# A change to a kernel

A Trainium2 kernel in raw Bass. Each change is traced through the code before it is run; then its result is given, and at the end why.

## The inputs

From the reference program:

~~~python
kernel_name = 'mk_perceiver_d2_seqx_r8_4ee57b'
~~~

The reference program's inputs, by name, type and shape:

~~~text
x: float32 [16, 64, 256]
ctx_512: float32 [16, 128, 64]
L0_xattn_Wq: float32 [2048, 256]
L0_xattn_w_kc_q: float32 [16, 128, 192]
L0_xattn_w_kc_kv: float32 [16, 128, 64]
L0_xattn_W_qr: float32 [16, 192, 64]
L0_xattn_W_kr: float32 [16, 64, 64]
L0_xattn_Wo: float32 [256, 2048]
L0_attn_c_attn_w: float32 [256, 768]
L0_attn_c_attn_b: float32 [768]
L0_attn_c_proj_w: float32 [256, 256]
L0_attn_c_proj_b: float32 [256]
L0_attn_cam_gate: float32 [128]
L0_attn_cam_w0: float32 [1]
L0_attn_cam_w1: float32 [1]
L0_ffn_w_gate: float32 [1024, 256]
L0_ffn_w_up: float32 [1024, 256]
L0_ffn_w_down: float32 [256, 1024]
L0_ffn_ln_weight: float32 [1024]
L1_xattn_Wq: float32 [2048, 256]
L1_xattn_w_kc_q: float32 [16, 128, 192]
L1_xattn_w_kc_kv: float32 [16, 128, 64]
L1_xattn_W_qr: float32 [16, 192, 64]
L1_xattn_W_kr: float32 [16, 64, 64]
L1_xattn_Wo: float32 [256, 2048]
L1_attn_W_Q: float32 [16, 256, 128]
L1_attn_b_Q: float32 [16, 128]
L1_attn_W_K: float32 [16, 256, 128]
L1_attn_b_K: float32 [16, 128]
L1_attn_W_V: float32 [16, 256, 128]
L1_attn_b_V: float32 [16, 128]
L1_attn_W_O: float32 [16, 128, 256]
L1_attn_b_O: float32 [256]
L1_ffn_w_gating: float32 [2, 256, 1024]
L1_ffn_w_linear: float32 [1024, 256]
~~~

## The kernel

This version passes the check below. Parts that the changes do not touch are left out, as marked.

~~~python
from contextlib import ExitStack
import numpy as np
import concourse.bass as bass
from concourse import mybir
ALU = mybir.AluOpType
ACT = mybir.ActivationFunctionType
AX = mybir.AxisListType
F32 = mybir.dt.float32
F16 = mybir.dt.float16
BF16 = mybir.dt.bfloat16
F8 = mybir.dt.float8e4
P = 128
B, S, D = 16, 64, 256
L, DC, DCQ, R, K = 128, 64, 192, 64, 128
H = 16
PAIRS = H // 2
TILES = B * S // P
CC = D // P
TH = TILES // 2
BH = B // 2
# ... lines 21 to 31 left out
def wait(eng, sem, value):
    if isinstance(value, int) and value <= 0:
        return
    eng.wait_ge(sem, value)
# ... lines 36 to 38 left out
def accumulate(nc, out, factors):
    last = len(factors) - 1
    for n, (lhs, rhs) in enumerate(factors):
        mm = nc.tensor.matmul(out, lhs, rhs, start=(n == 0), stop=(n == last))
    return mm
def split_factors(hi, lo, other_hi, other_lo):
    return [(hi, other_hi), (hi, other_lo), (lo, other_hi)]
def normalise_steps(nc, g, tag, first_bank=6, store=None, groups=((0, TH), (TH, TILES))):
    m = g.m
    moments_done, rstd_done = g.sem(f"{tag}_moments"), g.sem(f"{tag}_rstd")
    normed, turned = g.sem(f"{tag}_normed"), g.sem(f"{tag}_turned")
# ... lines 50 to 61 left out
        rows = slice(*groups[q])
# ... lines 63 to 66 left out
        rows = slice(*groups[q])
# ... lines 68 to 118 left out
def rotate_keys_steps(nc, g, own):
# ... lines 120 to 142 left out
    bank = [g.bank[k][:] for k in (6, 7)]
# ... lines 144 to 162 left out
    keys = Fields()
    keys.sync, keys.gpsimd, keys.tensor, keys.scalar, keys.vector = sync, gpsimd, tensor, scalar, vector
# ... lines 165 to 173 left out
def latent_query_steps(nc, g, tag, done, first_bank, products=1):
    m = g.m
    hi_done, lo_done = g.sem(f"{tag}_q_hi"), g.sem(f"{tag}_q_lo")
    HD = P // 2
# ... lines 178 to 183 left out
    def low(dve, n, u, half):
        dve.wait_ge(hi_done, 2 * (2 * n + half) + 2)
        src = g.bank[first_bank + half][:].rearrange("p (b s) -> p b s", b=BH)
        for e in range(2):
            at = (slice(half * BH, (half + 1) * BH), 2 * n + e)
# ... lines 189 to 193 left out
def prepare_attention_weights(nc, g, own):
    m, a = g.m, g.a
    raw = own.enter_context(nc.sbuf_tensor("raw_attn", [P, CC, 3 * D], F32))
# ... lines 197 to 243 left out
        after(nc.gpsimd.tensor_tensor(out=inverse[:], in0=m.ffn_mean[:], in1=minus_one[:], op=ALU.pow))
# ... lines 245 to 253 left out
def cross_project_plain(nc, g):
    m, a = g.m, g.a
    Q2 = DCQ // 2
    with ExitStack() as own:
        def sb(name, shape, dt):
            return own.enter_context(nc.sbuf_tensor(name, shape, dt))
# ... lines 260 to 277 left out
        LOADS = 6
        KEY_GROUPS = {1: (0, 1), PAIRS - 2: (2, 3)}
        prep = prepare_attention_weights(nc, g, own)
        keys = rotate_keys_steps(nc, g, own)
# ... lines 282 to 310 left out
        def _(pe):
# ... lines 312 to 341 left out
            def project(n, u, half):
# ... lines 343 to 346 left out
                factors = []
                for c in range(CC):
                    xs = [x[:, c, half * TH:(half + 1) * TH, :] for x in (m.xt_hi, m.xt_lo)]
# ... lines 350 to 428 left out
def cross_attention(nc, g, tag, ahead=None):
    m = g.m
    HP = PAIRS // 2
    with ExitStack() as own:
        def sb(name, shape, dt):
            return own.enter_context(nc.sbuf_tensor(f"{tag}_{name}", shape, dt))
        probs = [sb(f"probs{u}", [P, PAIRS, L], F32) for u in range(2)]
        probs_t = [sb(f"probs_t{u}", [P, PAIRS, P], F32) for u in range(2)]
        keys = [sb(f"keys{u}", [P, DC], F32) for u in range(2)]
# ... lines 438 to 444 left out
        turned, turn_kept = g.sem(f"{tag}_turned"), g.sem(f"{tag}_turn_kept")
        keys_kept = g.sem(f"{tag}_keys")
        mixed, mix_high, mix_kept = g.sem(f"{tag}_mixed"), g.sem(f"{tag}_mix_high"), g.sem(f"{tag}_mix_kept")
# ... lines 448 to 451 left out
        turn_bank = [g.bank[k][:].rearrange("p (n l) -> p n l", n=HP) for k in (2, 3)]
        mix_bank, out_bank = g.bank[4][:], g.bank[5][:, 0:D]
        mix_view = mix_bank.rearrange("p (n s) -> p n s", n=PAIRS)
# ... lines 455 to 459 left out
        def tile_loop(eng, step, after=lambda i: None):
# ... lines 461 to 470 left out
        def _(pe):
# ... lines 472 to 478 left out
            def score(j, u):
                for q in range(2):
                    wait(pe, exped, 2 * j + q - 3)
                    for n in range(HP):
                        at = 2 * (q * HP + n)
# ... lines 484 to 487 left out
            def mix(b, u):
# ... lines 489 to 495 left out
            def output(t, u, v):
# ... lines 497 to 499 left out
                for n in range(u * HP, (u + 1) * HP):
                    hi, lo = (c[v][:, n, :, :].rearrange("p b s -> p (b s)") for c in (ctx_hi, ctx_lo))
                    factors = split_factors(hi, lo, m.out_hi[:, n, :], m.out_lo[:, n, :])
# ... lines 503 to 549 left out
        def _(pool):
            def step(i, v, head, middle, tail):
                if not head:
                    return
                for u in range(2):
# ... lines 555 to 557 left out
                    for q in range(2):
                        at = slice(q * HP, (q + 1) * HP)
# ... lines 560 to 569 left out
        def _(dve):
            def invert(j, u, q):
                at = slice(q * HP, (q + 1) * HP)
# ... lines 573 to 575 left out
            def step(i, v, head, middle, tail):
                for u in range(2):
                    j, b = 2 * i + u, 2 * i + u - 2
                    for q in range(2):
                        if middle:
                            at = slice(q * HP, (q + 1) * HP)
# ... lines 582 to 586 left out
                    if head:
                        for q in range(2):
                            at = slice(q * HP, (q + 1) * HP)
# ... lines 590 to 611 left out
def self_attention_cam(nc, g, ln):
    m = g.m
    SCALE = 1.0 / float(np.sqrt(D // H))
    with ExitStack() as own:
        def sb(name, shape, dt=F32):
            return own.enter_context(nc.sbuf_tensor(f"sa_{name}", shape, dt))
# ... lines 618 to 621 left out
        probs_t = [sb(f"probs_t{w}", [P, P]) for w in range(2)]
# ... lines 623 to 628 left out
        qk_done, v_done = g.sem("sa_qk_done"), g.sem("sa_v_done")
        qk_kept, v_kept = g.sem("sa_qk_kept"), g.sem("sa_v_kept")
# ... lines 631 to 635 left out
        turned = [g.sem(f"sa_turned{w}") for w in range(2)]
        turn_kept = [g.sem(f"sa_turn_kept{w}") for w in range(2)]
        cam_done, cam_tanh, cam_kept = g.sem("sa_cam_done"), g.sem("sa_cam_tanh"), g.sem("sa_cam_kept")
        mixed, mix_kept = g.sem("sa_mixed"), g.sem("sa_mix_kept")
# ... lines 640 to 642 left out
        v_bank, out_bank = g.bank[1][:, 0:D], g.bank[5][:, 0:D]
        score_bank = [g.bank[2][:, w * P:(w + 1) * P] for w in range(2)]
        turn_bank = [g.bank[3][:, 0:P], g.bank[6][:, 0:P]]
        cam_bank = g.bank[4][:, 0:P]
        mix_bank = g.bank[7][:, 0:D].rearrange("p (c n) -> p c n", c=CC)
# ... lines 648 to 670 left out
        def _(pe):
# ... lines 672 to 675 left out
            def project_qk(i):
                wait(pe, qk_kept, i)
                for k in range(4):
                    factors = []
# ... lines 680 to 684 left out
            def project_v(i):
                wait(pe, v_kept, i)
                factors = []
# ... lines 688 to 737 left out
        def _(act):
# ... lines 739 to 742 left out
            def softmax_exp(w, t):
                act.wait_ge(maxed[w], t + 1)
                wait(act, turned[w], t)
                nc.scalar.activation(probs[w][:], masked[w][:], ACT.Exp, bias=neg_max[w][:], scale=-1.0,
                                     accum_out=total[w][:]).then_inc(exped[w], 1)
            def keep_turned(w, t, used):
                act.wait_ge(turned[w], t + 1)
                wait(act, used, t)
                nc.scalar.activation(probs_t[w][:], turn_bank[w], ACT.Copy).then_inc(turn_kept[w], 1)
            def step(i, u, head, tail, ahead):
# ... lines 753 to 770 left out
                if tail:
                    act.wait_ge(mixed, t + 1)
                    wait(act, out_done, t)
                    nc.scalar.activation(ctx_t[:], mix_bank, ACT.Copy).then_inc(mix_kept, 1)
            tile_loop(act, step)
        @block.vector
        def _(dve):
            dve.wait_ge(g.l0_loaded, 16 * L0_LOADS)
            nc.vector.scalar_tensor_tensor(layer_weight[:], m.cam_w1[:], 0.5, m.cam_w0[:],
                                           ALU.mult, ALU.add).then_inc(weighed, 1)
            dve.wait_ge(weighed, 2)
            nc.vector.tensor_scalar(sig[:], sig[:], 1.0, None, ALU.add).then_inc(weighed, 1)
# ... lines 783 to 786 left out
            def softmax_max(w, t):
# ... lines 788 to 791 left out
                nc.vector.tensor_tensor_reduce(
                    out=masked[w][:], in0=score_bank[w], in1=m.mask[:], scale=-SCALE, scalar=BIG,
                    op0=ALU.add, op1=ALU.min, accum_out=neg_max[w][:]).then_inc(maxed[w], 1)
# ... lines 795 to 800 left out
            def keep_qk(i, u):
                dve.wait_ge(qk_done, i + 1)
                wait(dve, scored[1], i - 1)
                nc.vector.tensor_tensor(qk[u][:], qk_bank, m.qk_bias[:].unsqueeze(2).broadcast_to([P, 4, P]),
                                        ALU.add).then_inc(qk_kept, 1)
            def keep_v(i, u):
                dve.wait_ge(v_done, i + 1)
                wait(dve, mixed, i - 1)
                nc.vector.tensor_tensor(v[u][:], v_bank, m.v_bias[:], ALU.add).then_inc(v_kept, 1)
            def step(i, u, head, tail, ahead):
# ... lines 811 to 833 left out
                if tail:
                    dve.wait_ge(out_done, t + 1)
                    dve.wait_ge(biased, 2)
                    nc.vector.tensor_tensor(m.x[:, t, :], m.x[:, t, :], out_bank,
                                            ALU.add).then_inc(added, 1)
# ... lines 839 to 841 left out
def ternary_ffn(nc, g):
    m = g.m
    FT, TWOS = FFN // P, TILES // 2
    with ExitStack() as own:
        def sb(name, shape, dt=F32):
            return own.enter_context(nc.sbuf_tensor(f"tf_{name}", shape, dt))
# ... lines 848 to 932 left out
        def _(act):
            def keep_x(q):
                act.wait_ge(x_turned, q + 1)
                nc.scalar.activation(x_t[:, :, q * TH:(q + 1) * TH, :], x_bank, ACT.Copy).then_inc(x_kept, 1)
# ... lines 937 to 942 left out
            def keep_h(t):
                act.wait_ge(h_turned, t + 1)
                wait(act, down_done, t - 1)
                nc.scalar.activation(h_t[t % 2][:], h_bank, ACT.Copy).then_inc(h_kept, 1)
# ... lines 947 to 962 left out
        def _(dve):
            def round_rows(q):
# ... lines 965 to 981 left out
                nc.vector.tensor_scalar(x_int[:, rows, :], rounded[:, rows, :], ROUND, QUANT_MAX,
                                        ALU.subtract, ALU.min).then_inc(x_ready, 1)
# ... lines 984 to 990 left out
            def mean_squares(k):
# ... lines 992 to 997 left out
                nc.vector.tensor_scalar(mean_sq[:, rows], mean_sq[:, rows], 1.0 / FFN, RMS_EPS,
                                        ALU.mult, ALU.add).then_inc(mean_done, 1)
            def round_h(k):
# ... lines 1001 to 1023 left out
                nc.vector.tensor_scalar(h_int[u][:], h[u][:], ROUND, QUANT_MAX,
                                        ALU.subtract, ALU.min).then_inc(h_ready, 1)
            def add(t):
                dve.wait_ge(down_done, t + 1)
                nc.vector.scalar_tensor_tensor(m.x[:, t, :], down_bank[t % 2], down_scale[:, t:t + 1],
                                               m.x[:, t, :], ALU.mult, ALU.add).then_inc(added, 1)
# ... lines 1030 to 1056 left out
def cross_project_rotary(nc, g):
    m, a = g.m, g.a
    QUADS, NCH, HALF = PAIRS // 2, 3, DCQ // 2
    UNITS = 2 * QUADS
    ORDER = (0, 2, 1)
    with ExitStack() as own:
        def sb(name, shape, dt=F32):
            return own.enter_context(nc.sbuf_tensor(f"r1_{name}", shape, dt))
# ... lines 1065 to 1071 left out
        turned = [sb(f"turned{r}", [P, 2, TH * P]) for r in range(3)]
        table_a, table_b = sb("table_a", [P, NCH, 2, S]), sb("table_b", [P, NCH, 2, S])
        loaded = g.r1_loaded
        tables, cleared = g.sem("r1_tables"), g.sem("r1_cleared")
# ... lines 1076 to 1086 left out
        LOADS, HD = 6, P // 2
# ... lines 1088 to 1095 left out
        def _(pool):
            for v in range(2):
                nc.gpsimd.memset(fold_outer[v][:], 0.0).then_inc(cleared, 1)
            ln.gpsimd(pool)
            for k in range(STEPS):
                pool.wait_ge(multiplied, 2 * k + 2)
                wait(pool, folded, k - 2)
                nc.gpsimd.tensor_tensor(out=turned[k % 3][:], in0=times_a[k % 2][:], in1=times_b[k % 2][:],
                                        op=ALU.add).then_inc(rotated, 1)
# ... lines 1105 to 1114 left out
        def _(pe):
# ... lines 1116 to 1125 left out
            def multiply_a(quad):
# ... lines 1127 to 1129 left out
                for w in range(2):
                    for c, p0, rows, h, f0 in A_PARTS:
                        at = w * HALF + f0
# ... lines 1133 to 1142 left out
            def big(k, w):
                unit, c = k // NCH, ORDER[k % NCH]
                quad, half = unit // 2, unit % 2
                if quad == 0 and k % NCH == 0 and w == 0:
                    pe.wait_ge(ln.ready, (half + 1) * ln.ready_count // 2)
# ... lines 1148 to 1151 left out
                factors = []
                for q in range(CC):
                    xs = [x[:, q, half * TH:(half + 1) * TH, :] for x in (m.xt_hi, m.xt_lo)]
                    ws = [t[quad % 2][:, q, w, c * P:(c + 1) * P] for t in (big_hi, big_lo)]
                    factors += split_factors(*ws, *xs)
                accumulate(nc, big_bank[index % 3], factors).then_inc(big_done, 1)
# ... lines 1158 to 1199 left out
        def _(act):
            def keep_g(quad, e):
# ... lines 1202 to 1204 left out
                for c in range(CC):
                    nc.scalar.activation(
                        big_hi[quad % 2][:, c, :, e * DCQ:(e + 1) * DCQ].rearrange("p w (h f) -> p w h f", h=2),
                        g_bank[c], ACT.Copy).then_inc(g_hi, 1)
            def keep_a(quad):
# ... lines 1210 to 1212 left out
                if quad < 2:
                    act.wait_ge(cleared, 2)
                nc.scalar.activation(fold_inner[v][:], a_bank[:, :, 1, :], ACT.Copy)
                for c, p0, rows, side in KEPT:
                    e = nc.scalar.activation(fold_outer[v][p0:p0 + rows, :, c // 2, side * DC:(side + 1) * DC],
                                             a_bank[p0:p0 + rows, :, c, :], ACT.Copy)
                e.then_inc(a_kept, 1)
            def keep_o(quad):
                act.wait_ge(o_done, quad + 1)
                nc.scalar.activation(m.out_hi[:, 2 * quad:2 * quad + 2, :], o_bank, ACT.Copy).then_inc(o_high, 1)
            def high(unit, side):
                act.wait_ge(folded, NCH * (unit + 1))
                n, half = 2 * (unit // 2) + side, unit % 2
                src = latent_bank[side][:].rearrange("p (b s) -> p b s", b=BH)
                for e in range(2):
                    nc.scalar.activation(m.q_stack[0:HD, half * BH:(half + 1) * BH, 2 * n + e, :],
                                         src[e * HD:(e + 1) * HD], ACT.Copy).then_inc(q_hi, 1)
# ... lines 1230 to 1249 left out
        def _(dve):
            def keep_g(quad, e):
                n = 2 * quad + e
                at = slice(e * DCQ, (e + 1) * DCQ)
                for c in range(CC):
                    dve.wait_ge(g_hi, CC * n + c + 1)
                    lo, hi = (t[quad % 2][:, c, :, at].rearrange("p w (h f) -> p w h f", h=2)
                              for t in (big_lo, big_hi))
                    ins = nc.vector.tensor_tensor(lo, g_bank[c], hi, ALU.subtract)
                ins.then_inc(g_lo, 1)
            def keep_o(quad):
                dve.wait_ge(o_high, quad + 1)
                pairs = slice(2 * quad, 2 * quad + 2)
                nc.vector.tensor_tensor(m.out_lo[:, pairs, :], o_bank, m.out_hi[:, pairs, :],
                                        ALU.subtract).then_inc(o_kept, 1)
            def rotate(k, w):
# ... lines 1266 to 1269 left out
                src = big_bank[index % 3].rearrange("p (b s) -> p b s", b=BH).unsqueeze(1)\
                    .broadcast_to([P, 2, BH, S])
                nc.vector.tensor_tensor(
                    (times_a, times_b)[w][k % 2][:].rearrange("p t (b s) -> p t b s", b=BH), src,
                    (table_a, table_b)[w][:, c].unsqueeze(2).broadcast_to([P, 2, BH, S]),
                    ALU.mult).then_inc(multiplied, 1)
            def low(unit, side):
                n, half = 2 * (unit // 2) + side, unit % 2
                dve.wait_ge(q_hi, 2 * (2 * unit + side) + 2)
                src = latent_bank[side][:].rearrange("p (b s) -> p b s", b=BH)
                for e in range(2):
                    at = (slice(half * BH, (half + 1) * BH), 2 * n + e)
                    nc.vector.tensor_tensor(m.q_stack[HD:P, at[0], at[1], :], src[e * HD:(e + 1) * HD],
                                            m.q_stack[0:HD, at[0], at[1], :], ALU.subtract).then_inc(q_lo, 1)
# ... lines 1284 to 1320 left out
def split_rotary_high(nc, g, act, n, f, trips):
    m = g.m
    act.wait_ge(g.ra_loaded[f % 2], 16 * trips)
    nc.scalar.activation(m.ra_w_hi[f][:], m.ra_raw[f % 2][:], ACT.Copy).then_inc(g.ra_w_high, 1)
def split_rotary_low(nc, g, pool, n, f):
    m = g.m
    pool.wait_ge(g.ra_w_high, n + 1)
    nc.gpsimd.tensor_tensor(out=m.ra_w_lo[f][:], in0=m.ra_raw[f % 2][:], in1=m.ra_w_hi[f][:],
                            op=ALU.subtract).then_inc(g.ra_split, 1)
# ... lines 1330 to 1341 left out
def self_attention_rotary(nc, g, ln):
    m, a = g.m, g.a
    SCALE = 1.0 / float(np.sqrt(P))
    HD = P // 2
    TP = TH // 2
    with ExitStack() as own:
        def sb(name, shape, dt=F32):
            return own.enter_context(nc.sbuf_tensor(f"ra_{name}", shape, dt))
        raw, bias, v_bias, wo = m.ra_raw, m.ra_bias, m.ra_v_bias, m.ra_wo
        cos, sin, mask, out_bias = m.ra_cos, m.ra_sin, m.ra_mask, m.ra_out_bias
        w_hi, w_lo = m.ra_w_hi, m.ra_w_lo
        direct = [[sb(f"direct{f}{k}", [P, TH, P]) for k in range(2)] for f in range(2)]
        crossed = [sb(f"crossed{k}", [P, TH, P]) for k in range(2)]
# ... lines 1355 to 1361 stand in the diff
        neg_max = [sb(f"neg_max{f}", [P, TH]) for f in range(2)]
        total = [sb(f"total{f}", [P, TH]) for f in range(2)]
        inverse = [sb(f"inverse{f}", [P, TH]) for f in range(2)]
        loaded, bias_loaded, v_bias_loaded, tables = g.ra_loaded, g.ra_bias_loaded, g.ra_v_bias_loaded, g.ra_tables
        biased, w_split, w_high = g.sem("ra_biased"), g.ra_split, g.ra_w_high
        qk_done, v_done, v_kept = g.sem("ra_qk_done"), g.sem("ra_v_done"), g.sem("ra_v_kept")
        crossing, roped = g.sem("ra_crossing"), g.sem("ra_roped")
# ... lines 1369 to 1375 stand in the diff
        summed, added = g.sem("ra_summed"), g.sem("ra_added")
        qk_bank = [g.bank[0], g.bank[1]]
# ... lines 1378 to 1384 stand in the diff
        def unit_loop(eng, step):
            for n in range(4):
                step(n, n % 4, 0, 0)
            with eng.Fori(1, H // 4) as i:
                for f in range(4):
# ... lines 1390 to 1397 left out
        def stages(n):
            if not isinstance(n, int):
# ... lines 1400 to 1402 left out
        def _(sp):
            def load_bias(n):
# ... lines 1405 to 1407 left out
                sp.dma_start(bias[v][:], a["l1_attn_b"][n % H]).then_inc(bias_loaded[v], 16)
            def load_v_bias(n):
                v = n % 2
                sp.wait_ge(v_bias_loaded[v], 16 * (n // 2))
                sp.wait_ge(mix_kept, n - 1)
                sp.dma_start(v_bias[v][:], a["l1_attn_bv"][n % H]).then_inc(v_bias_loaded[v], 16)
# ... lines 1414 to 1418 left out
                if 2 <= n - 2 < UNITS:
                    load_bias(n - 2)
                if 2 <= n - 5 < UNITS:
                    load_v_bias(n - 5)
            for k, name in enumerate(("l1_gate", "l1_up", "l1_down")):
# ... lines 1424 to 1430 stand in the diff
                nc.gpsimd.tensor_tensor(out=m.x[:, rows, :], in0=m.x[:, rows, :],
                                        in1=out_bias[:].unsqueeze(1).broadcast_to([P, TH, D]),
                                        op=ALU.add).then_inc(biased, 1)
            def step(n, f, i, half):
                project, score, mix, out = stages(n)
                e = f % 2
                if project:
                    for k in range(2):
                        pool.wait_ge(crossing, 2 * n + k + 1)
                        nc.gpsimd.tensor_tensor(out=direct[e][k][:], in0=direct[e][k][:],
                                                in1=crossed[k][:], op=ALU.add).then_inc(roped, 1)
                if score:
                    pool.wait_ge(inverted, n)
                    nc.gpsimd.tensor_tensor(out=probs[1 - e][:], in0=probs[1 - e][:],
                                            in1=inverse[1 - e][:].unsqueeze(2).broadcast_to([P, TH, S]),
                                            op=ALU.mult).then_inc(normed, 1)
                if not isinstance(n, int) or n + 2 < UNITS:
                    split_rotary_low(nc, g, pool, n + 2, (f + 2) % 4)
                if isinstance(n, int) and n in (H, UNITS - 4):
                    pool.wait_ge(tables, 64)
                    add_bias(0 if n == H else 1)
                if isinstance(n, int) and n < 4:
                    heads = slice(n * HQ, (n + 1) * HQ)
                    pool.wait_ge(wo_high, n + 1)
                    nc.gpsimd.tensor_tensor(out=wo_lo[:, heads, :], in0=wo[:, heads, :], in1=wo_hi[:, heads, :],
                                            op=ALU.subtract).then_inc(wo_low, 1)
            unit_loop(pool, step)
        @block.tensor
        def _(pe):
            def project_to(n, f, rows, k):
                wait(pe, crossing, 2 * n + k - 1)
                factors = []
                for c in range(CC):
                    xs = [x[:, c, rows, :] for x in (m.xt_hi, m.xt_lo)]
                    factors += split_factors(w_hi[f][:, k, c, :], w_lo[f][:, k, c, :], *xs)
                accumulate(nc, qk_bank[k][:], factors).then_inc(qk_done, 1)
            def output(n, e, half):
                pe.wait_ge(mix_kept, n - 2)
                pe.wait_ge(wo_low, 1 if isinstance(n, int) and n < 4 else 4)
                first, last = (isinstance(n, int) and (n - 3) % H == at for at in (0, H - 1))
# ... lines 1471 to 1473 left out
                head = (n - 3) % H if isinstance(n, int) else n - 3 - half * H
                for q in range(TP):
                    for k in range(2):
                        hi, lo = (z[1 - e][:, 2 * q + k, :] for z in (z_hi, z_lo))
                        factors = split_factors(hi, lo, wo_hi[:, head, :], wo_lo[:, head, :])
                        for j, (lhs, rhs) in enumerate(factors):
                            mm = nc.tensor.matmul(out_bank[q][:, k, :], lhs, rhs,
                                                  start=(first and k == 0 and j == 0),
                                                  stop=(last and j == len(factors) - 1), skip_group_check=True)
                mm.then_inc(summed, 1)
            def step(n, f, i, half):
                project, score, mix, out = stages(n)
                e = f % 2
                rows = slice(half * TH, (half + 1) * TH)
                if isinstance(n, int) and n == H:
                    pe.wait_ge(ln.ready, ln.ready_count)
# ... lines 1490 to 1495 stand in the diff
                    for t in range(TH):
                        for b in range(2):
                            at, k = slice(b * S, (b + 1) * S), t % 2
                            mm = nc.tensor.matmul(score_bank[k * HD:(k + 1) * HD, t - k + b, :], direct[1 - e][0][:, t, at],
# ... lines 1500 to 1509 stand in the diff
                                                 m.ident[:])
                    mm.then_inc(turned, 1)
                if isinstance(n, int) and n == 2:
                    for k in (2, 3):
# ... lines 1514 to 1535 stand in the diff
        def _(act):
            def step(n, f, i, half):
                project, score, mix, out = stages(n)
                e = f % 2
                if not isinstance(n, int) or n + 2 < UNITS:
                    wait(act, v_done, n - 1)
                    split_rotary_high(nc, g, act, n + 2, (f + 2) % 4, 2 * i + f // 2 + 2)
# ... lines 1543 to 1554 stand in the diff
                    for t in range(TH):
                        ins = nc.scalar.activation(probs[1 - e][:, t, :], masked[1 - e][:, t, :], ACT.Exp,
                                                   bias=neg_max[1 - e][:, t:t + 1], scale=-1.0,
                                                   accum_out=total[1 - e][:, t:t + 1])
                    ins.then_inc(exped, 1)
                if project:
                    act.wait_ge(v_done, n + 1)
                    wait(act, mixed, n - 3)
                    nc.scalar.activation(v_sb[f][:], v_bank, ACT.Copy).then_inc(v_kept, 1)
                if mix:
# ... lines 1565 to 1571 stand in the diff
                        ln.high(act, k)
                if isinstance(n, int) and n < 4:
                    act.wait_ge(g.ra_wo_loaded, 16)
                    heads = slice(n * HQ, (n + 1) * HQ)
                    nc.scalar.activation(wo_hi[:, heads, :], wo[:, heads, :], ACT.Copy).then_inc(wo_high, 1)
            unit_loop(act, step)
        @block.vector
        def _(dve):
            def rope(n, e, trips, k):
# ... lines 1581 to 1585 left out
                for dst, lo, out_lo, table, rows in (
                        (direct[e][k], 0, 0, cos, P), (crossed[k], HD, 0, sin, HD),
                        (crossed[k], 0, HD, sin, HD)):
                    ins = nc.vector.scalar_tensor_tensor(
                        dst[out_lo:out_lo + rows].rearrange("p t (b s) -> p (t b) s", b=2),
                        src[lo:lo + rows], bias[e][lo:lo + rows, k:k + 1],
                        table[lo:lo + rows].unsqueeze(1).broadcast_to([rows, BH, S]),
                        ALU.add, ALU.mult)
                ins.then_inc(crossing, 1)
            def step(n, f, i, half):
                project, score, mix, out = stages(n)
# ... lines 1597 to 1602 stand in the diff
                    dve.wait_ge(scored, n)
                    nc.vector.scalar_tensor_tensor(masked[1 - e][:], score_bank, -SCALE,
                                                   mask[:, 0:S].unsqueeze(1).broadcast_to([P, TH, S]),
                                                   ALU.mult, ALU.add).then_inc(limited, 1)
                    dve.wait_ge(limited, n)
                    nc.vector.tensor_reduce(neg_max[1 - e][:], masked[1 - e][:], AX.X, ALU.min).then_inc(maxed, 1)
                if project:
                    rope(n, e, 2 * i + f // 2 + 1, 1)
                if isinstance(n, int) and n == 0:
                    ln.statistics(dve, 1)
                if isinstance(n, int) and n == 1:
                    ln.scale(dve, 1)
                if isinstance(n, int) and n >= 3 and (n - 3) % H == H - 1:
                    dve.wait_ge(biased, (n - 3) // H + 1)
                    dve.wait_ge(summed, n - 2)
                    for q in range(TP):
                        at = slice((n - 3) // H * TH + 2 * q, (n - 3) // H * TH + 2 * q + 2)
                        nc.vector.tensor_tensor(m.x[:, at, :], m.x[:, at, :], out_bank[q],
                                                ALU.add).then_inc(added, 1)
                if score:
# ... lines 1623 to 1633 stand in the diff
            dve.wait_ge(tables, 64)
            unit_loop(dve, step)
def gated_ffn_fp8(nc, g):
    m, a = g.m, g.a
    FT = FFN // P
    with ExitStack() as own:
        def sb(name, shape, dt=F32):
            return own.enter_context(nc.sbuf_tensor(f"gf_{name}", shape, dt))
# ... lines 1642 to 1655 left out
        def store_x8(turn, k):
            return nc.scalar.activation(x8[:, :, 2 * k:2 * k + 2, :], turn, ACT.Copy, saturate=False)
# ... lines 1658 to 1662 left out
        block = own.enter_context(nc.Block())
# ... lines 1664 to 1681 left out
        def _(pe):
            def step(i, u):
                v = 1 - u
                if has(i, 0):
                    for q in range(2):
                        cols = slice(q * 512, (q + 1) * 512)
                        wait(pe, gate_kept, 2 * (i - 1) + q + 1)
                        accumulate(nc, gate_bank[q], [(x8[:, c, i, :], w8[0][:, c, cols])
                                                      for c in range(CC)]).then_inc(gated, 1)
                        wait(pe, up_kept, 2 * (i - 1) + q + 1)
                        accumulate(nc, up_bank[q], [(x8[:, c, i, :], w8[1][:, c, cols])
                                                    for c in range(CC)]).then_inc(upped, 1)
                if has(i, 3):
                    pe.wait_ge(h_kept, i - 2)
                    wait(pe, down_kept, i - 3)
                    accumulate(nc, down_bank, [(h8[v][:, c, :], w8[2][:, c, :])
# ... lines 1698 to 1710 left out
        def _(act):
            def step(i, u):
                v = 1 - u
                if has(i, 0):
                    for q in range(2):
                        act.wait_ge(upped, 2 * i + q + 1)
                        wait(act, multiplied, 2 * (i - 2) + q + 1)
                        nc.scalar.activation(up[u][:, q, :], up_bank[q], ACT.Copy).then_inc(up_kept, 1)
# ... lines 1719 to 1721 left out
                if has(i, 3):
                    act.wait_ge(down_done, i - 2)
                    wait(act, added, i - 4)
                    nc.scalar.activation(down[v][:], down_bank, ACT.Copy).then_inc(down_kept, 1)
            for k in range(3):
                act.wait_ge(g.gf_loaded, 48)
                nc.scalar.activation(w8[k][:].rearrange("p a b -> p (a b)"), m.gf_raw[:, k, :], ACT.Copy,
# ... lines 1729 to 1732 left out
        def _(dve):
            def step(i, u):
# ... lines 1735 to 1752 left out
                if has(i, 4):
                    dve.wait_ge(down_kept, i - 3)
                    nc.vector.tensor_tensor(m.x[:, i - 4, :], m.x[:, i - 4, :], down[u][:],
                                            ALU.add).then_inc(added, 1)
            ln.vector(dve)
            tile_loop(dve, step)
def build_program(nc, a):
# ... lines 1760 to 1766 stand in the diff
        m.kcos, m.ksin = sb("kcos_sb", [P, DC]), sb("ksin_sb", [P, DC])
        m.ident, m.ident_h = sb("ident_sb", [P, P]), sb("ident_h_sb", [P, P], BF16)
        m.minus_half = sb("minus_half", [P, 1])
        m.kv2 = sb("kv2", [P, B, 2, DC])
        m.kvt_hi, m.kvt_lo = sb("kvt_hi", [P, B, L], F16), sb("kvt_lo", [P, B, L], F16)
        m.all_stats, m.all_moments = sb("all_stats", [P, TILES, 6]), sb("all_moments", [P, TILES, 2])
        m.all_var, m.all_rstd = sb("all_var", [P, TILES]), sb("all_rstd", [P, TILES])
        m.all_xn = sb("all_xn", [P, TILES, D])
        m.wq = [sb(f"wq{u}", [P, 2, D]) for u in range(2)]
        m.wkr = [sb(f"wkr{u}", [R, 2, DC]) for u in range(2)]
        m.wkv = [sb(f"wkv{u}", [P, 2, DC]) for u in range(2)]
        m.wo = [sb(f"wo{u}", [P, 2, D]) for u in range(2)]
# ... lines 1779 to 1785 stand in the diff
            return layer_sems[-1]
        g.sem = sem
        g.fixed = g.sem("fixed")
        g.passed = ctx.enter_context(nc.semaphore("passed"))
        g.r1_loaded = [ctx.enter_context(nc.semaphore(f"r1_loaded{u}")) for u in range(2)]
        g.ra_loaded = [ctx.enter_context(nc.semaphore(f"ra_loaded{v}")) for v in range(2)]
        g.ra_bias_loaded = [ctx.enter_context(nc.semaphore(f"ra_bias_loaded{v}")) for v in range(2)]
        g.ra_v_bias_loaded = [ctx.enter_context(nc.semaphore(f"ra_v_bias_loaded{v}")) for v in range(2)]
        g.ra_tables, g.ra_wo_loaded = (ctx.enter_context(nc.semaphore(f"ra_{n}")) for n in ("tables", "wo_loaded"))
        g.ra_w_high, g.ra_split = (ctx.enter_context(nc.semaphore(f"ra_{n}")) for n in ("w_high", "split"))
        g.gf_loaded = ctx.enter_context(nc.semaphore("gf_loaded"))
        with ExitStack() as layer:
            def lb(name, shape, dt=F32):
                return layer.enter_context(nc.sbuf_tensor(f"l0_{name}", shape, dt))
# ... lines 1800 to 1802 left out
            m.v_bias, m.proj_bias = lb("v_bias", [P, D]), lb("proj_bias", [P, D])
# ... lines 1804 to 1809 left out
            m.q_stack = layer.enter_context(nc.sbuf_tensor("l0_q_stack", [P, B, H, S], F16))
            m.out_hi = layer.enter_context(nc.sbuf_tensor("l0_out_hi", [P, PAIRS, D], F16))
            m.out_lo = layer.enter_context(nc.sbuf_tensor("l0_out_lo", [P, PAIRS, D], F16))
# ... lines 1813 to 1822 left out
        m.ra_bias, m.ra_v_bias = ([sb(f"ra_{n}{v}", [P, w]) for v in range(2)] for n, w in (("bias", 2), ("v_bias", 1)))
        m.ra_cos, m.ra_sin, m.ra_mask = sb("ra_cos", [P, S]), sb("ra_sin", [P, S]), sb("ra_mask", [P, P])
        m.ra_out_bias, m.ra_wo = sb("ra_out_bias", [P, D]), sb("ra_wo", [P, H, D])
        with ExitStack() as layer:
            m.q_stack = layer.enter_context(nc.sbuf_tensor("l1_q_stack", [P, B, H, S], F16))
            m.out_hi = layer.enter_context(nc.sbuf_tensor("l1_out_hi", [P, PAIRS, D], F16))
            m.out_lo = layer.enter_context(nc.sbuf_tensor("l1_out_lo", [P, PAIRS, D], F16))
# ... lines 1830 to 1834 left out
def shape_tables():
# ... lines 1836 to 1838 left out
    half = DC // 2
    block = np.arange(P) // S
# ... lines 1841 to 1843 left out
    ksin[:, :half] *= -1.0
    first = np.arange(2 * DCQ) % (DCQ // 2)
    second = first + DCQ // 2
    q = np.repeat(angles(S, DCQ), 2, axis=1)
    qcos, qsin = (t.astype(np.float32).T for t in (np.cos(q), np.sin(q)))
    qtable_a, qtable_b = (np.stack(t, axis=1).reshape(-1, P, 2, S).transpose(1, 0, 2, 3)
                          for t in ((qcos[first], qsin[second]), (-qsin[first], qcos[second])))
    r = np.concatenate([angles(S, P)] * 2, axis=1).T
    rsin = np.sin(r)
    rsin[P // 2:] *= -1.0
    row = np.arange(P)
    causal = np.where(row[None, :] <= (row % S)[:, None], 0.0, 1e30).astype(np.float32)
# ... lines 1856 to 1864 left out
def laid_out(inputs):
# ... lines 1866 to 1868 left out
    put("x", np.asarray(inputs["x"]).reshape(B * S, D))
    put("ctx", np.asarray(inputs["ctx_512"]))
# ... lines 1871 to 1880 left out
    bias = np.asarray(inputs["L0_attn_c_attn_b"])
    put("l0_qk_bias", bias[:2 * D].reshape(4, P).T)
    put("l0_v_bias", bias[2 * D:])
# ... lines 1884 to 1911 left out
def kernel(**inputs):
# ... lines 1913 to 1918 left out
    a["out"] = nc.dram_tensor("out_dram", (B * S, D), F32, kind="ExternalOutput").ap()
    build_program(nc, a)
    r = launch(nc, [{f"{name}_dram": v for name, v in arrays.items()}], core_ids=[0])
    return r.results[0]["out_dram"].reshape(B, S, D)
~~~

## The check

Each version is built for the chip and then run in the instruction-level simulator with its race detector on. The run must end, and the outputs must be finite and agree with the reference within bounds. A version can fail by a data race, a semaphore race, a deadlock, NaN or inf, wrong values, a read of memory that it has not written, or a refusal by the build. The simulator fills memory that was never written with NaN and refuses most reads of bytes that still belong to an earlier tile.

## Change 1, to the kernel above

~~~diff
--- before.py
+++ after.py
@@ -1355,7 +1355,7 @@
         v_sb = [sb(f"v{f}", [P, TH, P]) for f in range(4)]
         masked = [sb(f"masked{f}", [P, TH, S]) for f in range(2)]
         probs = [sb(f"probs{f}", [P, TH, S]) for f in range(2)]
-        probs_t = sb("probs_t", [P, TH, 2, S])
+        probs_t = sb("probs_t", [P, TH, S])
         z_hi = [sb(f"z_hi{f}", [P, TH, P], F16) for f in range(2)]
         z_lo = [sb(f"z_lo{f}", [P, TH, P], F16) for f in range(2)]
         wo_hi, wo_lo = sb("wo_hi", [P, H, D], F16), sb("wo_lo", [P, H, D], F16)
@@ -1369,7 +1369,7 @@
         scored, limited, maxed = g.sem("ra_scored"), g.sem("ra_limited"), g.sem("ra_maxed")
         exped = g.sem("ra_exped")
         inverted, normed = g.sem("ra_inverted"), g.sem("ra_normed")
-        turned, turn_kept, cleared = g.sem("ra_turned"), g.sem("ra_turn_kept"), g.sem("ra_cleared")
+        turned, turn_kept = g.sem("ra_turned"), g.sem("ra_turn_kept")
         mixed, z_high, mix_kept = g.sem("ra_mixed"), g.sem("ra_z_high"), g.sem("ra_mix_kept")
         wo_high, wo_low = g.sem("ra_wo_high"), g.sem("ra_wo_low")
         HQ = H // 4
@@ -1378,7 +1378,8 @@
         v_bank = g.bank[2][:].rearrange("p (t n) -> p t n", t=TH)
         score_bank = g.bank[3][:, 0:TH * S].rearrange("p (t n) -> p t n", t=TH)
         turn_bank = g.bank[4][:, 0:TH * S]
-        mix_bank = g.bank[5][:]
+        mix_bank = g.two_banks[:, :, 0:2 * P].rearrange("p q (k b s) -> p q k b s", k=2, b=2)
+        mix_view = g.two_banks[:, :, 0:2 * P]
         out_bank = [g.bank[k][:].rearrange("p (t n) -> p t n", t=2) for k in (6, 7)]
         block = own.enter_context(nc.Block())
         UNITS = 2 * H
@@ -1424,7 +1425,6 @@
                 sp.dma_start(m.gf_raw[:, k, :], a[name]).then_inc(g.gf_loaded, 16)
         @block.gpsimd
         def _(pool):
-            nc.gpsimd.memset(probs_t[:], 0.0).then_inc(cleared, 1)
             ln.rstd(pool, 1)
             def add_bias(half):
                 rows = slice(half * TH, (half + 1) * TH)
@@ -1490,6 +1490,7 @@
                 if project:
                     pe.wait_ge(w_split, n + 1)
                     project_to(n, f, rows, 0)
+                    project_to(n, f, rows, 1)
                 if score:
                     pe.wait_ge(roped, 2 * n)
                     wait(pe, limited, n - 1)
@@ -1500,10 +1501,17 @@
                                                   direct[1 - e][1][:, t, at], start=True, stop=True)
                     mm.then_inc(scored, 1)
                 if project:
-                    project_to(n, f, rows, 1)
+                    wait(pe, v_kept, n)
+                    for t in range(TH):
+                        factors = []
+                        for c in range(CC):
+                            xs = [x[:, c, half * TH + t, :] for x in (m.xt_hi, m.xt_lo)]
+                            factors += split_factors(*xs, w_hi[f][:, 2, c, :], w_lo[f][:, 2, c, :])
+                        mm = accumulate(nc, v_bank[:, t, :], factors)
+                    mm.then_inc(v_done, 1)
                 if mix:
                     pe.wait_ge(normed, n - 1)
-                    wait(pe, turn_kept, n - 2)
+                    wait(pe, mix_kept, n - 2)
                     for q in range(TP):
                         mm = nc.tensor.transpose(turn_bank[:, q * P:(q + 1) * P],
                                                  probs[e][:, 2 * q:2 * q + 2, :].rearrange("p t n -> p (t n)"),
@@ -1514,22 +1522,13 @@
                         ln.transpose(pe, k)
                 if out:
                     output(n, e, half)
-                if project:
-                    wait(pe, v_kept, n)
-                    for t in range(TH):
-                        factors = []
-                        for c in range(CC):
-                            xs = [x[:, c, half * TH + t, :] for x in (m.xt_hi, m.xt_lo)]
-                            factors += split_factors(*xs, w_hi[f][:, 2, c, :], w_lo[f][:, 2, c, :])
-                        mm = accumulate(nc, v_bank[:, t, :], factors)
-                    mm.then_inc(v_done, 1)
                 if mix:
                     pe.wait_ge(turn_kept, n - 1)
-                    wait(pe, mix_kept, n - 2)
-                    for t in range(TH):
-                        mm = nc.tensor.matmul(mix_bank[:, t * P:(t + 1) * P], v_sb[(f + 2) % 4][:, t, :],
-                                              probs_t[:, t, :, :].rearrange("p b s -> p (b s)"),
-                                              start=True, stop=True)
+                    for k in range(2):
+                        for q, b in ((0, 0), (1, 1), (0, 1), (1, 0)):
+                            t, keys = 2 * q + k, slice(b * HD, (b + 1) * HD)
+                            mm = nc.tensor.matmul(mix_bank[:, q, k, b, :], v_sb[(f + 2) % 4][keys, t, :],
+                                                  probs_t[keys, t, :], start=True, stop=True)
                     mm.then_inc(mixed, 1)
             unit_loop(pe, step)
         @block.scalar
@@ -1543,12 +1542,8 @@
                 if mix:
                     act.wait_ge(turned, n - 1)
                     wait(act, mixed, n - 2)
-                    if isinstance(n, int) and n == 2:
-                        act.wait_ge(cleared, 1)
-                    for b in range(2):
-                        at = slice(b * HD, (b + 1) * HD)
-                        ins = nc.scalar.activation(probs_t[at, :, b, :], turn_bank[at].rearrange("p (a s) -> p a s", a=TH), ACT.Copy)
-                    ins.then_inc(turn_kept, 1)
+                    nc.scalar.activation(probs_t[:].rearrange("p t s -> p (t s)"), turn_bank,
+                                         ACT.Copy).then_inc(turn_kept, 1)
                 if score:
                     act.wait_ge(maxed, n)
                     wait(act, turned, n - 2)
@@ -1565,7 +1560,7 @@
                     act.wait_ge(mixed, n - 1)
                     wait(act, summed, n - 3)
                     act.wait_ge(v_bias_loaded[e], 16 * (2 * i + f // 2))
-                    nc.scalar.activation(z_hi[e][:].rearrange("p t n -> p (t n)"), mix_bank,
+                    nc.scalar.activation(z_hi[e][:].rearrange("p (q k) n -> p q (k n)", q=2), mix_view,
                                          ACT.Identity, bias=v_bias[e][:]).then_inc(z_high, 1)
                 if isinstance(n, int) and n == 2:
                     for k in (2, 3):
@@ -1597,6 +1592,11 @@
                 e = f % 2
                 if project:
                     rope(n, e, 2 * i + f // 2 + 1, 0)
+                if out:
+                    dve.wait_ge(z_high, n - 2)
+                    lo, hi = (z[1 - e][:].rearrange("p (q k) n -> p q (k n)", q=2) for z in (z_lo, z_hi))
+                    nc.vector.scalar_tensor_tensor(lo, mix_view, v_bias[1 - e][:], hi,
+                                                   ALU.add, ALU.subtract).then_inc(mix_kept, 1)
                 if score:
                     wait(dve, exped, n - 2)
                     dve.wait_ge(tables, 64)
@@ -1623,11 +1623,6 @@
                     dve.wait_ge(exped, n)
                     wait(dve, normed, n - 2)
                     nc.vector.reciprocal(inverse[1 - e][:], total[1 - e][:]).then_inc(inverted, 1)
-                if mix:
-                    dve.wait_ge(z_high, n - 1)
-                    nc.vector.scalar_tensor_tensor(z_lo[e][:].rearrange("p t n -> p (t n)"), mix_bank,
-                                                   v_bias[e][:], z_hi[e][:].rearrange("p t n -> p (t n)"),
-                                                   ALU.add, ALU.subtract).then_inc(mix_kept, 1)
                 if isinstance(n, int) and n == 2:
                     for k in (2, 3):
                         ln.low(dve, k)
@@ -1760,7 +1755,10 @@
     with ExitStack() as ctx:
         def sb(name, shape, dt=F32):
             return ctx.enter_context(nc.sbuf_tensor(name, shape, dt))
-        bank = [ctx.enter_context(nc.psum_tensor(f"bank{k}", [P, 512], F32)) for k in range(8)]
+        bank = [ctx.enter_context(nc.psum_tensor(f"bank{k}", [P, 512], F32)) for k in range(4)]
+        two_banks = ctx.enter_context(nc.psum_tensor("bank45", [P, 2, 512], F32))
+        bank += [two_banks[:, k, :] for k in range(2)]
+        bank += [ctx.enter_context(nc.psum_tensor(f"bank{k}", [P, 512], F32)) for k in (6, 7)]
         m = Fields()
         m.x = sb("x_res", [P, TILES, D])
         m.xt_hi, m.xt_lo = sb("xt_hi", [P, CC, TILES, P], F16), sb("xt_lo", [P, CC, TILES, P], F16)
@@ -1779,7 +1777,7 @@
         m.wkcq1 = [sb(f"wkcq1{u}", [P, 2, DCQ]) for u in range(2)]
         m.wqr1 = [sb(f"wqr1{u}", [R, 2, DCQ]) for u in range(2)]
         g = Fields()
-        g.m, g.a, g.bank = m, a, bank
+        g.m, g.a, g.bank, g.two_banks = m, a, bank, two_banks
         layer_sems = []
         def sem(name):
             layer_sems.append(nc.alloc_semaphore(name=name))
~~~

### Trace

1. The hunks, in order.
- `probs_t` shrinks from [P, 4, 2, 64] to [P, 4, 64].
- The semaphore `cleared` is dropped.
- `mix_bank` and `mix_view` become columns 0:256 of both halves of `g.two_banks`.
- The GpSimd memset of `probs_t` goes.
- `project_to(n, f, rows, 1)` moves before the scores.
- The v projection (bank 2, `v_kept`, `v_done`) moves before the transposes, which now wait on `mix_kept` instead of `turn_kept`.
- The mix becomes eight 64-row matmuls, and its own `mix_kept` wait goes.
- ScalarE keeps `turn_bank` in one copy, without the `cleared` wait.
- `z_hi` reads `mix_view`.
- The VectorE `z_lo` step moves from `mix` at step n to `out` one step later, with parity `1 - e`.
- Banks 4 and 5 become one tensor `bank45`, exported as `g.two_banks`.

2. Geometry. TH = 4, TP = 2, HD = S = 64, P = 128. `two_banks[:, q, :]` is bank 4 + q. `turn_bank = g.bank[4][:, 0:TH * S]` is columns 0:256 of bank 4. `mix_bank[:, 0]` covers the same columns of bank 4, and `mix_bank[:, 1]` columns 0:256 of bank 5. The transposes and the q = 0 mix outputs therefore share bytes, which they did not before. PSUM use stays at 4 + 2 + 2 = 8 banks.

3. Stages. The body of `stages` is left out. The printed counts (`scored` n, `mixed` n - 1, `summed` n - 2) put unit u at project u, score u + 1, mix u + 2, out u + 3.

4. Does the mix overwrite bank 4 before ScalarE has copied the transposes? At n = 2 the mix waits `pe.wait_ge(turn_kept, n - 1)` = 1, raised by the single copy of step 2. At n = 10 it needs 9, the ninth copy, made at step 10. The increment is still one per step and sits on the only reader of `turn_bank`, so this closes.

5. Do the next transposes overwrite the mix result before it is read? At step n they wait `mix_kept >= n - 2`. Count c of `mix_kept` is raised at VectorE step c + 2, which handles the mix of step c + 1. At n = 2 the value is 0 and is skipped. At n = 3 the value 1 comes from VectorE step 3, which reads the mix of step 2. At n = 33, the last mix, 31 comes from step 33 and covers the mix of step 32. That VectorE read waits `z_high >= n - 2`, so ScalarE's read of `mix_view` finished first. Both readers are covered and they do not overlap on the bank.

6. Is the dropped `turn_kept >= n - 2` wait still implied? The previous step's mix already waited for that count, earlier in the TensorE stream. The dropped `mix_kept` wait before the mix is the same wait, now placed earlier in the same step. Both orderings survive.

7. Is there a cycle through the new wait? TensorE step n needs VectorE step n to reach `z_lo`. Before it VectorE runs step n - 1 and `rope(n, ..., 0)`, whose waits are left out; its source is `qk_bank[0]`, written at the top of TensorE step n. `z_high >= n - 2` comes from ScalarE step n - 1, which needs `mixed >= n - 2` and `v_done >= n`, both TensorE step n - 1, and `maxed >= n - 1`, VectorE step n - 1. GpSimd's `normed >= n - 1` is from step n - 1. The bank-5 and bank-4 readers all depend on earlier work, so the chain ends.

8. The moved projections. `project_to(n, f, rows, 1)` waits `crossing >= 2n`, raised by the second rope of step n - 1, which follows `scored >= n - 1` of step n - 1. The v projection waits `v_kept >= n`, ScalarE step n - 1. Neither needs anything later in TensorE step n. ScalarE's `wait(act, v_done, n - 1)` only becomes easier to meet.

9. Other waiters on `mix_kept`. `output` at step n waits n - 2, raised at VectorE step n, which writes `z_lo[1 - e]`, the buffer `output` reads. The overwrite of `z_lo[1 - e]` at step n against `output` of step n - 2: `z_high >= n - 2` is ScalarE step n - 1, behind `wait(act, summed, n - 4)`, exactly that output. `load_v_bias(m)` waits `mix_kept >= m - 1`, unit m - 2, the last reader of that slot; the count per unit is unchanged. At the last step, n = 34, `out` holds and the 32nd increment is issued.

10. Values and the removed memset. Transposing `probs[e][:, 2q:2q+2, :]` swaps partition and (t, key) halves. The score matmul placed tile parity k on partitions and b in slot `t - k + b`, so the result has (b, key) on partitions and (q, k, query) on columns. Hence `probs_t[keys, t, :]` with t = 2q + k holds batch b's keys for tile t. The product with `v_sb[keys, t, :]` is [128, 64], placed at (q, k, b), which matches `"p (q k) n -> p q (k n)"`. The copy writes all 128 × 256 elements before the mix, so no zero fill is needed, and `cleared` has no remaining user in this function.

11. Two row tiles in one bank. Each mix matmul has 64 contraction rows starting at partition 0 or 64, so b selects the row tile, and each output covers all 128 partitions. The Trainium skill, TensorE: Matmul & The Clock Gate, states that matmuls in distinct row groups run concurrently, starting a few nanoseconds apart. The Trainium skill, PSUM — Partial Sum Buffer, states that different row tiles may not write one bank at once, that software must synchronise them, and that such a pair raises the collision error. The issue order as (bank, row tile) is (4, 0), (5, 64), (4, 64), (5, 0), then the same again for k = 1. Neighbours use different banks, except where they also differ in both. But the first and third write bank 4 from different row tiles, as do the second and fourth for bank 5, and the third and fifth for bank 4. No semaphore wait stands between any of the eight; only the last carries `then_inc(mixed, 1)`. Program order gives start and completion order, not exclusion: the third may overlap the first unless the second, on the same rows, holds it back, and the Trainium skill does not say that it does. The old mix used full 128-row matmuls, so this hazard is new.

12. Weighing. The semaphore counts, the aliasing of bank 4 and the layout all close on printed lines. What stays open is step 11: writes from two row tiles into one bank with queue order alone between them, first met at n = 2. The interleaving separates neighbours only and supplies no wait. The forecast is a PSUM bank conflict reported as a data race; a pass would follow only if the one intervening matmul counts as separation.

Verdict before the run: it fails with a data race (chance of passing: 42 in 100).

### Result

The version failed with a data race.

~~~text
PsumBankConflict: PSUM bank conflict (core 0): PE WRITE(bank45) and the earlier PE WRITE(bank45) both use PSUM bank 4, partitions 0-31, and nothing orders them: the earlier instruction is PE instruction #2623 and engine PE is only synchronized with PE instructions through #2614. PSUM collision: two Tensor Engine matmuls from different row tiles (stationary operands at SBUF partitions 0 and 64, tiling mode 64x128) write the same PSUM bank quadrant (partitions 0-127 and 0-127) without ordering. The PE array runs different row tiles of one tiling mode concurrently; on trn2 this is NRT error 1004 (PSUM_COLLISION) at 4 or more fp32 columns per matmul and silently wrong sums at 1-2 columns.
Prior Instruction I-7023 :  PE Matmult wait:S[ra_turn_kept]>=1 out=[dt.float32@bank45_set:[[1024, 128], [1, 64]]] in=[dt.float32@ra_probs_t_set:[[256, 64], [1, 64]], dt.float32@ra_v0_set:[[512, 64], [1, 128]]] start_tensor_calc=True stop_tensor_calc=True tile_size=(64, 128) tile_position=(0, 0) 
Current Instruction I-7025 :  PE Matmult out=[dt.float32@bank45_set+64:[[1024, 128], [1, 64]]] in=[dt.float32@ra_probs_t_set+16384:[[256, 64], [1, 64]], dt.float32@ra_v0_set+32768:[[512, 64], [1, 128]]] start_tensor_calc=True stop_tensor_calc=True tile_size=(64, 128) tile_position=(64, 0) 
~~~

## Trying a fix

Step 11 found it: I-7023, tile_position (0, 0), and I-7025, tile_position (64, 0), are the first and third mix matmuls, both in PSUM bank 4. PE is synchronized only through #2614, before #2623. Choosing the bank by b instead of q separates the row tiles.

~~~diff
--- before.py
+++ after.py
@@ -1379,6 +1379,5 @@
         score_bank = g.bank[3][:, 0:TH * S].rearrange("p (t n) -> p t n", t=TH)
         turn_bank = g.bank[4][:, 0:TH * S]
-        mix_bank = g.two_banks[:, :, 0:2 * P].rearrange("p q (k b s) -> p q k b s", k=2, b=2)
-        mix_view = g.two_banks[:, :, 0:2 * P]
+        mix_bank = g.two_banks[:, :, 0:TH * S].rearrange("p b (t s) -> p b t s", t=TH)
         out_bank = [g.bank[k][:].rearrange("p (t n) -> p t n", t=2) for k in (6, 7)]
         block = own.enter_context(nc.Block())
@@ -1528,5 +1527,5 @@
                         for q, b in ((0, 0), (1, 1), (0, 1), (1, 0)):
                             t, keys = 2 * q + k, slice(b * HD, (b + 1) * HD)
-                            mm = nc.tensor.matmul(mix_bank[:, q, k, b, :], v_sb[(f + 2) % 4][keys, t, :],
+                            mm = nc.tensor.matmul(mix_bank[:, b, t, :], v_sb[(f + 2) % 4][keys, t, :],
                                                   probs_t[keys, t, :], start=True, stop=True)
                     mm.then_inc(mixed, 1)
@@ -1561,6 +1560,8 @@
                     wait(act, summed, n - 3)
                     act.wait_ge(v_bias_loaded[e], 16 * (2 * i + f // 2))
-                    nc.scalar.activation(z_hi[e][:].rearrange("p (q k) n -> p q (k n)", q=2), mix_view,
-                                         ACT.Identity, bias=v_bias[e][:]).then_inc(z_high, 1)
+                    for b in range(2):
+                        ins = nc.scalar.activation(z_hi[e][:, :, b * S:(b + 1) * S], mix_bank[:, b, :, :],
+                                                   ACT.Identity, bias=v_bias[e][:])
+                    ins.then_inc(z_high, 1)
                 if isinstance(n, int) and n == 2:
                     for k in (2, 3):
@@ -1595,7 +1596,9 @@
                 if out:
                     dve.wait_ge(z_high, n - 2)
-                    lo, hi = (z[1 - e][:].rearrange("p (q k) n -> p q (k n)", q=2) for z in (z_lo, z_hi))
-                    nc.vector.scalar_tensor_tensor(lo, mix_view, v_bias[1 - e][:], hi,
-                                                   ALU.add, ALU.subtract).then_inc(mix_kept, 1)
+                    for b in range(2):
+                        lo, hi = (z[1 - e][:, :, b * S:(b + 1) * S] for z in (z_lo, z_hi))
+                        ins = nc.vector.scalar_tensor_tensor(lo, mix_bank[:, b, :, :], v_bias[1 - e][:], hi,
+                                                             ALU.add, ALU.subtract)
+                    ins.then_inc(mix_kept, 1)
                 if score:
                     wait(dve, exped, n - 2)
~~~

Row tile 0 now writes only bank 4 and row tile 64 only bank 5, each in columns 0:256. The two reads per engine put batch b back into columns b * S of each z tile, and the last read carries the one increment, so the counts stay. Transposes remain ordered by mix_kept and turn_kept. A fault hidden behind the first one, in the moved steps or the longer streams, is the remaining risk; a pass is likely. Chance of passing: 85 in 100.

The patched version passed the check.

The run confirms that one row tile per bank in the mix clears the conflict and that the counts and the layout of the z tiles hold under the check; the patched version was not run on a chip. The patch cures the fault without an added wait and keeps the 64-row mix. It gives up the single read of both banks on ScalarE and on VectorE: each now issues two.

## Why change 1 failed

The rule is that matmuls from different row tiles of one tiling mode may not write one PSUM bank quadrant unless software orders them; the Trainium skill, PSUM — Partial Sum Buffer, states it. Disjoint columns do not help. Before the change each mix matmul took all 128 rows over a zero-padded `probs_t`, so the mix had no two row tiles.

A chip may be exposed too: that page reports error 1004 from 4 fp32 columns, and these matmuls write 64. Whether this pair overlaps with one matmul between them is not run.

The trace in hindsight. Step 11 decided it, and step 12 placed it at n = 2. One clause of step 11 is false, "except where they also differ in both": the banks run 4, 5, 4, 5, 4, 5, 4, 5, so all seven neighbouring pairs differ in bank, with no exception.

The result settles the doubt of step 12 for the check: one intervening matmul is not counted as ordering. It does not settle the chip's timing. Steps 3, 7 and 9 rested on left-out lines: `stages`, the waits of `rope` and the last step n = 34. The trace named no second fault, and the patched version showed none.

To carry over. When a matmul is split into contractions on different row tiles, here 64 rows from partitions 0 and 64, list the bank and row tile of every matmul in the loop, not just of neighbours. Within one tiling mode, each bank quadrant must receive one row tile, or a semaphore wait or an explicit drain must separate the writes; alternating banks in issue order is not ordering.
